# A change to a kernel

A Trainium2 kernel in raw Bass. Each change is traced through the code before it is run; then its result is given, and at the end why.

## The kernel

This version passes the check below. Parts that the changes do not touch are left out, as marked.

~~~python
from contextlib import ExitStack
import numpy as np
import concourse.bass as bass
from concourse import mybir
ALU = mybir.AluOpType
ACT = mybir.ActivationFunctionType
F32 = mybir.dt.float32
I32 = mybir.dt.int32
BF16 = mybir.dt.bfloat16
AX = mybir.AxisListType.X
T = 4096
NB, S = 16, 256
TW = 512
NT = T // TW
C = 8
NC = S // C
EARLY = [
    ("wk", 128), ("wq", 128), ("wv", 128), ("wout", 128), ("f1", 512), ("f2", 512),
    ("q1", 128), ("k1", 128), ("v1", 128), ("o1", 128), ("w11", 256), ("w12", 256),
    ("gw1", 4), ("dw1", 64), ("dw2", 1),
]
WEIGHTS = [
# ... lines 23 to 26 left out
BIASES = [
# ... lines 28 to 35 left out
CONSTS = [
# ... lines 37 to 41 left out
ECONSTS = [("sel", 1024), ("dq", 256), ("dk", 256)]
def offsets(table):
    at, n = {}, 0
    for name, w in table:
        at[name] = (n, w)
        n += w
    return at, n
WAT, NW = offsets(WEIGHTS)
EAT, NE = offsets(EARLY + ECONSTS)
BAT, NBI = offsets(BIASES)
CAT, NCO = offsets(CONSTS)
def constants():
# ... lines 54 to 82 left out
    c["desc"] = np.tile(8.0 - np.arange(8), (128, 1))
    c["par"] = (p[:, None] // 64 == (p[None, :] // C) % 2)
    c["i40"] = np.tile(np.arange(40)[None, :], (128, 1))
    c["pcol"] = p[:, None]
    c["colr"] = np.tile(np.concatenate([(p // 8) % 4 == r for r in range(4)])[None, :], (128, 1))
    c["colr"] = np.tile(c["colr"], 1)
    return {n: np.asarray(a, np.float32) for n, a in c.items()}
class Eng:
    def __init__(self, sem):
        self.sem, self.n, self.items = sem, 0, []
    def __call__(self, fn, *waits):
        self.items.append((fn, flat(waits), True))
        self.n += 1
        return (self.sem, self.n)
    def chain(self, fn, *waits):
        return self(fn, (self.sem, self.n), *waits)
    def last(self):
        return (self.sem, self.n)
    def dma(self, fn, tok, *waits):
        self.items.append((lambda e: fn(e).then_inc(tok[0], 16), flat(waits), False))
    def play(self, eng):
        seen = {}
        for fn, waits, counted in self.items:
            for sem, v in waits:
                if v > seen.get(id(sem), 0):
                    eng.wait_ge(sem, v)
                    seen[id(sem)] = v
            r = fn(eng)
            if counted:
                r.then_inc(self.sem, 1)
def flat(waits):
    out = []
    for w in waits:
        if isinstance(w, list):
            out += flat(w)
        elif w is not None:
            out.append(w)
    return out
class Ring:
    def __init__(self, ids):
        self.idle = [(k, []) for k in ids]
        self.n = len(self.idle)
    def get(self):
        return self.idle.pop(0)
    def free(self, k, *toks):
        self.idle.append((k, list(toks)))
    def reset(self):
        assert len(self.idle) == self.n
        self.idle = [(k, []) for k, _ in sorted(self.idle)]
def pipe(gens, depth):
    gens = iter(gens)
    live = []
    while True:
        if len(live) < depth:
            g = next(gens, None)
            if g is not None:
                live.append(g)
        if not live:
            return
        for g in list(live):
            if next(g, 1) is not None:
                live.remove(g)
def program(nc, xT, early, wts, bia, con, m1, m2, m3, outT):
    with ExitStack() as ctx:
        def sb(name, shape, dt=F32):
            return ctx.enter_context(nc.sbuf_tensor(name, shape, dt))
        def sem(name):
            return ctx.enter_context(nc.semaphore(name))
        A, V, G, P, SP = (Eng(sem("s_" + n)) for n in ("act", "dve", "pool", "pe", "sp"))
        BIG = [sb(f"big{i}", [128, T]) for i in range(8)]
        WT = sb("wt", [128, NW])
        BI = sb("bi", [128, NBI])
        CO = sb("co", [128, NCO])
        MW = sb("mw", [128, 8192])
        TMP = sb("tmp", [128, 9, TW])
        SM = sb("sm", [128, 1100])
        PS = ctx.enter_context(nc.psum_tensor("ps", [128, 8, 512], F32))
        def W(n, a=0, b=None):
            if n in EAT:
                o, w = EAT[n]
                return MW[:, 2048 + o + a:2048 + o + (w if b is None else b)]
            o, w = WAT[n]
            return WT[:, o + a:o + (w if b is None else b)]
        def B(n, a=0, b=None):
            o, w = BAT[n]
            return BI[:, o + a:o + (w if b is None else b)]
        def K(n, a=0, b=None):
            if n in EAT:
                return W(n, a, b)
            o, w = CAT[n]
            return CO[:, o + a:o + (w if b is None else b)]
        smat = [0]
        def small(n):
            a = smat[0]
            smat[0] += n
            assert smat[0] <= 1100
            return SM[:, a:a + n]
        PB = Ring(range(8))
        TB = Ring(range(9))
        RST = small(32)
        RR = Ring(range(8))
        def mm(out, lhsT, rhs, start=True, stop=True):
            return lambda e: e.matmul(out, lhsT, rhs, start=start, stop=stop)
        def mms(*fs):
            def go(e):
                for f in fs:
                    r = f(e)
                return r
            return go
        def act(out, in_, f, scale=1.0, bias=None, **kw):
            if f == ACT.Copy:
                return lambda e: e.activation(out, in_, f, scale=scale, **kw)
            return lambda e: e.activation(out, in_, f, bias=K("zero")[0:out.shape[0], :] if bias is None else bias,
                                          scale=scale, **kw)
        def tt(out, a, b, op):
            return lambda e: e.tensor_tensor(out, a, b, op)
        def ts(out, a, s1, s2, op0, op1=None):
            if op1 is None:
                return lambda e: e.tensor_scalar(out, a, s1, None, op0)
            return lambda e: e.tensor_scalar(out, a, s1, s2, op0, op1)
        def stt(out, a, s, b, op0, op1):
            return lambda e: e.scalar_tensor_tensor(out=out, in0=a, scalar=s, in1=b, op0=op0, op1=op1)
        def ttr(out, a, b, acc):
            return lambda e: e.tensor_tensor_reduce(out, a, b, 1.0, 0.0, ALU.mult, ALU.add, acc)
        def red(out, a, op=ALU.add):
            return lambda e: e.tensor_reduce(out, a, AX, op)
        def rcp(out, a):
            return lambda e: e.reciprocal(out, a)
        def tr(out, a):
            n = a.shape[0]
            return lambda e: e.transpose(out, a, K("ident")[0:n, 0:n])
        def cp(out, a):
            return lambda e: e.tensor_copy(out, a)
        MU, AD, SU, MX, MN = ALU.mult, ALU.add, ALU.subtract, ALU.max, ALU.min
        def bar():
            toks = [e.last() for e in (A, V, G, P)]
            for e in (A, V, G, P):
                e.items.append((lambda eng: None, toks, False))
            for r in (PB, TB, RR):
                r.reset()
            return toks
        def sl(t):
            return slice(t * TW, (t + 1) * TW)
        s_x, s_w, s_c, s_m1, s_m2, s_m3 = (sem(n) for n in ("d_x", "d_w", "d_c", "d_m1", "d_m2", "d_m3"))
        X = BIG[1]
# ... lines 228 to 235 left out
        def rstd_gen(sq, k, eps, mean, res, floor=None, n=TW):
# ... lines 237 to 254 left out
            res.append((b, p))
        def ln_gen(src, dst, t, eps=None, gb=None, rms=False, wait=()):
            s = sl(t)
            if not rms:
                b, w = PB.get()
                p = P(mm(PS[:, b, :], K("mean"), src[:, s]), w, *wait)
                yield
                v = V(tt(dst[:, s], src[:, s], PS[:, b, :], SU), p)
# ... lines 263 to 279 left out
            if gb is not None and len(gb) == 2:
                yield
                A(act(dst[:, s], dst[:, s], ACT.Identity, bias=gb[1]), v)
        def lin_gen(t, dst, w, src, f, bias=None, scale=1.0):
            b, wt = PB.get()
            p = P(mm(PS[:, b, :], w, src[:, sl(t)]), wt)
            yield
            a = A(act(dst[:, sl(t)], PS[:, b, :], f, bias=bias, scale=scale), p)
            PB.free(b, a)
        def ffn_gen(t, src, w1, b1, nh, func, w2, fin):
            bo, wo = PB.get()
            hs = []
# ... lines 292 to 310 left out
        pipe((ln_gen(X, XN, t) for t in range(NT)), 4)
        bar()
        pipe((ln_gen(XN, XR, t, eps=K("eps6"), gb=[B("nw")], rms=True) for t in range(NT)), 4)
# ... lines 314 to 332 left out
        pipe([g for t in range(NT) for g in (phi_gen(t, KB, W("wk"), EK), phi_gen(t, Q, W("wq")),
                                              lin_gen(t, VT, W("wv"), XR, ACT.Copy))], 4)
        qs = small(8)
# ... lines 336 to 346 left out
        RND = 12582912.0
# ... lines 348 to 354 left out
        def fin0(t):
            def f(b, p):
                V(stt(X[:, sl(t)], PS[:, b, :], B("f2b"), X[:, sl(t)], AD, AD), p)
                return V.chain(tt(X[:, sl(t)], X[:, sl(t)], XN[:, sl(t)], AD))
            return f
        pipe((ffn_gen(t, XN, lambda j: W("f1", 128 * j, 128 * j + 128), lambda j: B("f1b", j, j + 1), 4, ACT.Relu,
                      lambda j: W("f2", 128 * j, 128 * j + 128), fin0(t)) for t in range(NT)), 2)
        bar()
        def cv(buf, c, r=slice(0, 128)):
            return buf[r, 128 * c:128 * c + 128]
        U = BIG[7]
        Mst = U[:, 0:1024].rearrange("p (a d) -> p a d", a=8)
        Mun = U[:, 1024:2048].rearrange("p (a d) -> p a d", a=8)
        EKBL = U[:, 2048:3072].rearrange("p (a h f) -> p a h f", a=8, h=2)
        RT = [U[:, 3072:3776].rearrange("p (j x) -> p j x", j=8), TMP[:, 0:2, :].rearrange("p a n -> p (a n)")[:, 0:704]
              .rearrange("p (j x) -> p j x", j=8)]
        EXP = TMP[:, 2:4, :].rearrange("p a n -> p (a n)")[:, 0:704].rearrange("p (j x) -> p j x", j=8)
# ... lines 372 to 377 left out
        SC = [TMP[:, 6 + i, :] for i in range(2)]
# ... lines 379 to 381 left out
        KEM = [XN[:, 256 * i:256 * i + 256].rearrange("p (k n) -> p k n", k=2) for i in range(2)]
        def sv(i):
            o = SC[i]
            return dict(ek=o[:, 0:64], kap=o[:, 64:65], eb=o[:, 65:66], vs=o[:, 66:67], c=o[:, 67:68],
                        G=o[:, 68:92], e1=o[:, 92:172], rep=o[:, 172:252], B=o[:, 252:260], F=o[:, 260:268],
                        x=o[:, 268:356], t8=o[:, 356:364], kapn=o[:, 364:365], nB=o[:, 365:373],
                        K3=o[:, 373:400], C2=o[:, 400:424], d8=o[:, 424:432], u8=o[:, 432:440])
        st = small(64)
# ... lines 390 to 412 left out
        def outer(a, n, b, m):
            return (a.rearrange("p (x y) -> p x y", y=1).broadcast_to((128, n, m)),
                    b.rearrange("p (x y) -> p x y", x=1).broadcast_to((128, n, m)))
# ... lines 416 to 518 left out
        for _ in prep(0):
# ... lines 520 to 522 left out
        P_, q_ = Pst, qst
# ... lines 524 to 662 left out
        pipe((mo_gen(b_) for b_ in range(NB)), 4)
        bar()
        X = BIG[0]
        XG, XA, QF, KF, YF = BIG[2], BIG[3], BIG[4], BIG[5], BIG[6]
        XN = BIG[1]
        pipe((ln_gen(X, XN, t) for t in range(NT)), 4)
# ... lines 669 to 673 left out
        gsc = small(32)
        def group_norm(src, dst, g_, b_):
            for n in range(NB):
                V.chain(lambda e, n=n: e.bn_stats(bst, src[:, n * S:(n + 1) * S]))
# ... lines 678 to 715 left out
        pipe([g for t in range(NT) for g in (qk_gen(t, W("q1"), QF, "dq"), qk_gen(t, W("k1"), KF, "dk"))], 3)
        bar()
        AB = BIG[7]
        KM = [AB[:, 1024 * i:1024 * i + 1024].rearrange("p (r n) -> p r n", r=4) for i in range(2)]
        VM = [AB[:, 2048 + 1024 * i:3072 + 1024 * i].rearrange("p (a r n) -> p a r n", a=2, r=4) for i in range(2)]
        KT_ = [BIG[6][:, 256 * i:256 * i + 256].rearrange("p (a n) -> p a n", a=2) for i in range(2)]
        VTK = [BIG[6][:, 512 + 256 * i:768 + 256 * i].rearrange("p (a n) -> p a n", a=2) for i in range(2)]
        SBD = [BIG[6][:, 1024 + 128 * i:1152 + 128 * i] for i in range(2)]
        YT = [BIG[6][:, 1280 + 256 * i:1536 + 256 * i] for i in range(2)]
        S1 = [BIG[6][:, 1792 + 1024 * i:2816 + 1024 * i].rearrange("p (a r n) -> p a r n", a=2, r=4) for i in range(2)]
        setfree = [[], []]
# ... lines 727 to 789 left out
        pipe((ret_gen(n) for n in range(NB)), 2)
        bar()
        group_norm(XA, XG, B("fg1"), B("fb1"))
        def fin1(t):
            def f(b, p):
                v = V(stt(X[:, sl(t)], PS[:, b, :], B("b12"), X[:, sl(t)], AD, AD), p)
                return V.chain(tt(X[:, sl(t)], X[:, sl(t)], XA[:, sl(t)], AD))
            return f
# ... lines 798 to 800 left out
        R = [BIG[7][:, 256 * i:256 * i + 256] for i in range(8)]
        def r3(ap, n):
            return ap[:, 0:32 * n].rearrange("p (b e) -> p b e", e=n)
        def bc(ap, n):
            return ap.rearrange("p (b e) -> p b e", e=1).broadcast_to((128, 32, n))
        def logits(wt, n, bias, dst):
            p = P(mms(*[mm(PS[:, 0, n * k:n * k + n], XN[:, 128 * k:128 * k + 128], wt) for k in range(32)]))
            if bias is None:
                V.chain(cp(dst[:, 0:32 * n], PS[:, 0, 0:32 * n]), p)
            else:
                V.chain(tt(r3(dst, n), r3(PS[:, 0, :], n),
                           bias.rearrange("p (b e) -> p b e", b=1).broadcast_to((128, 32, n)), AD), p)
        def softmax8(lg, n, tmp):
            m, z = small(32), small(32)
            V.chain(red(m, r3(lg, n), MX))
            V.chain(tt(r3(lg, n), r3(lg, n), bc(m, n), SU))
            a = A(act(lg[:, 0:32 * n], lg[:, 0:32 * n], ACT.Exp), V.last())
            V.chain(red(z, r3(lg, n)), a)
            V.chain(rcp(z, z))
            V.chain(tt(r3(lg, n), r3(lg, n), bc(z, n), MU))
        def moe(n, nh, w1, b1, func, w2, b2, wtok, waits):
            def gen(t, e_):
                b, w = PB.get()
# ... lines 824 to 829 left out
                PB.free(b, a0)
                def fin(bo, p):
                    v = V(stt(TMP[:, kb, :], PS[:, bo, :], b2(e_), TMP[:, kb, :], AD, MU), p, a0)
                    v2 = V.chain(tt(X[:, sl(t)], X[:, sl(t)], TMP[:, kb, :], AD))
                    TB.free(kb, v2)
                    return v
# ... lines 836 to 890 left out
        pipe((ln_gen(X, XN, t) for t in range(NT)), 4)
# ... lines 892 to 894 left out
        def xt_gen(k, dst):
            b, w = PB.get()
            p = P(mms(*[tr(PS[:, b, 128 * j:128 * j + 128], XN[:, 128 * (k + j):128 * (k + j) + 128])
                        for j in range(4)]), w)
            yield
            a = A(act(dst[:, 128 * k:128 * k + 512], PS[:, b, :], ACT.Copy), p)
            PB.free(b, a)
        pipe((xt_gen(4 * k, XT) for k in range(8)), 2)
        bar()
        d_idx = nc.dram_tensor("d_idx", (4096,), mybir.dt.uint32).ap()
        d_xt = nc.dram_tensor("d_xt", (4096, 136), F32).ap()
        d_acc = nc.dram_tensor("d_acc", (4096, 128), F32).ap()
        d_xs = nc.dram_tensor("d_xs", (5120, 128), F32).ap()
        d_ys = nc.dram_tensor("d_ys", (5120, 128), F32).ap()
# ... lines 909 to 913 left out
        IX = small(32).bitcast(mybir.dt.uint32)
        def views(a, n, b, m):
            return (a[:, 0:n].rearrange("p (x y) -> p x y", y=1).broadcast_to((128, n, m)),
                    b.rearrange("p (x y) -> p x y", x=1).broadcast_to((128, n, m)))
# ... lines 918 to 922 left out
        V.chain(lambda e: e.memset(thr, 0.0))
        def b32(ap):
            return ap.rearrange("p (b e) -> p b e", b=1).broadcast_to((128, 32, 8))
        for bit in range(29, -1, -1):
# ... lines 927 to 934 left out
        def prefix(m, out, tmp):
            p = P(mms(mm(PS[:, 0, 0:256], K("lt"), m), mm(PS[:, 0, 256:512], K("one"), m)), V.last())
            V.chain(cp(tmp, PS[:, 0, 256:512]), p)
            x, y = tmp, out
            for sh in (1, 2, 4, 8, 16):
                V.chain(cp(y[:, 0:8 * sh], x[:, 0:8 * sh]))
                V.chain(tt(y[:, 8 * sh:256], x[:, 8 * sh:256], x[:, 0:256 - 8 * sh], AD))
                x, y = y, x
            V.chain(tt(x, x, PS[:, 0, 256:512], SU))
            V.chain(tt(out, x, PS[:, 0, 0:256], AD))
# ... lines 945 to 961 left out
        OH = BIG[4][:, :].bitcast(BF16).rearrange("p (x n) -> p x n", n=32)
        OL = BIG[5][:, :].bitcast(BF16).rearrange("p (x v n) -> p x v n", v=2, n=16)
        V.chain(tt(OH, *views(ph, 256, K("i40", 0, 32), 32), ALU.is_equal))
        LO = BIG[6][:, 0:2048].bitcast(BF16).rearrange("p (x n) -> p x n", n=16)
# ... lines 966 to 975 left out
        IDX = BIG[6][:, 2048:2048 + 32].bitcast(mybir.dt.uint32).rearrange("p (h l) -> p h l", h=2)
# ... lines 977 to 1006 left out
        def gx(e_):
            return BIG[3][:, 544 * e_:544 * e_ + 544] if e_ < 7 else BIG[7][:, 0:544]
        def experts2():
            YO = [BIG[5][:, 512 * i:512 * i + 512] for i in range(8)]
            def gen(e_):
# ... lines 1012 to 1035 left out
                kk, aa = hs[3]
                p = P(mm(PS[:, bo, :], MW[:, 4096 + 512 * e_ + 384:4096 + 512 * e_ + 512], TMP[:, kk, :],
                         start=False, stop=True), aa)
                TB.free(kk, p)
                yield
                k, w = TB.get()
                a = A(act(TMP[:, k, :], PS[:, bo, :], ACT.Identity, bias=B("m2b2", e_, e_ + 1)), p, w)
                yield
                p = P(mms(*[tr(PS[:, bo, 128 * q:128 * q + 128], TMP[:, k, 128 * q:128 * q + 128]) for q in range(4)]), a)
                TB.free(k, p)
                yield
                for q in range(4):
                    v = V(ts(YO[e_][:, 128 * q:128 * q + 128], PS[:, bo, 128 * q:128 * q + 128],
                             gx(e_)[:, 136 * q + 128 + e_:136 * q + 129 + e_], None, MU), p)
                PB.free(bo, v)
                before = (s_s[e_ - 1], 64) if e_ else (s_z, 64)
                for q in range(4):
                    c = 4 * e_ + q
                    src = YO[e_][:, 128 * q:128 * q + 128]
                    G.dma(lambda e, src=src, c=c: e.indirect_dma_start(
                        d_acc, bass.IndirectOffsetOnAxis(ap=IX[:, c:c + 1], axis=0), src, None, compute_op=AD),
                        (s_s[e_], 0), v, before)
            pipe((gen(e_) for e_ in range(8)), 2)
            s_a = sem("d_a")
            SP.dma(lambda e: e.dma_start(BIG[6][:, :].rearrange("p (b d) -> p b d", b=32),
                                         d_acc.rearrange("(b p) d -> p b d", p=128)), (s_a, 16), (s_s[7], 64), bar())
            for k in range(8):
                b, w = PB.get()
                p = P(mms(*[tr(PS[:, b, 128 * q:128 * q + 128], BIG[6][:, 512 * k + 128 * q:512 * k + 128 * q + 128])
                            for q in range(4)]), w, (s_a, 16))
                v = V(tt(X[:, 512 * k:512 * k + 512], X[:, 512 * k:512 * k + 512], PS[:, b, :], AD), p)
                PB.free(b, v)
        XP = DG[0:32, 0:2048].rearrange("p (b d) -> p b d", b=16)
        for q_ in range(4):
            b, w = PB.get()
            p = P(mms(*[tr(PS[0:32, b, 128 * j:128 * j + 128],
                           XN[:, 256 * (4 * q_ + j) + 96:256 * (4 * q_ + j) + 128]) for j in range(4)]), w)
            a = A(act(XP[:, 4 * q_:4 * q_ + 4, :], PS[0:32, b, :].rearrange("p (b d) -> p b d", b=4), ACT.Copy), p)
            PB.free(b, a)
        bar()
        wm, wz = small(32), small(32)
        SCL = 128 ** -0.5
        def win_gen(k):
            half = k % 2
            nk = 160 if half else 128
            q0 = 128 * k
            b, w = PB.get()
            p = P(mm(PS[:, b, 0:nk], XN[:, q0:q0 + 128], XN[:, q0 + 128 - nk:q0 + 128]), w)
            yield
            kt, w = TB.get()
            sc_ = TMP[:, kt, 0:nk]
            v = V(stt(sc_, PS[:, b, 0:nk], SCL, K("band") if half else K("band0"), MU, AD), p, w)
            PB.free(b, v)
            v = V.chain(red(wm[:, k:k + 1], sc_, MX))
            v = V.chain(ts(wm[:, k:k + 1], wm[:, k:k + 1], -1.0, None, MU))
            yield
            a = A(act(sc_, sc_, ACT.Exp, bias=wm[:, k:k + 1], accum_out=wz[:, k:k + 1]), v)
            yield
            v = V(rcp(wz[:, k:k + 1], wz[:, k:k + 1]), a)
            v = V.chain(ts(sc_, sc_, wz[:, k:k + 1], None, MU))
            yield
            b, w = PB.get()
            fs = [tr(PS[:, b, 0:128], sc_[:, nk - 128:nk])]
            if half:
                fs.append(tr(PS[0:32, b, 128:256], sc_[:, 0:32]))
            p = P(mms(*fs), v, w)
            yield
            a = A(act(TMP[:, kt, 256:384], PS[:, b, 0:128], ACT.Copy), p)
            if half:
                a = A(act(TMP[0:32, kt, 384:512], PS[0:32, b, 128:256], ACT.Copy), p)
            yield
            fs = [mm(PS[:, b, 256:384], XT3[:, k, :], TMP[:, kt, 256:384], stop=not half)]
            if half:
                fs.append(mm(PS[:, b, 256:384], XP[:, k // 2, :], TMP[0:32, kt, 384:512], start=False))
            p = P(mms(*fs), a)
            TB.free(kt, p)
            yield
            v = V(tt(X1[:, q0:q0 + 128], PS[:, b, 256:384], XN[:, q0:q0 + 128], AD), p)
            PB.free(b, v)
        pipe((win_gen(k) for k in range(32)), 4)
        bar()
        pipe((ln_gen(X1, X1, t, gb=[B("g21"), B("be21")]) for t in range(NT)), 4)
        bar()
        def kn_gen(src, dst, n0, n):
            k, w = TB.get()
            a = A(act(TMP[:, k, 0:n], src[:, n0:n0 + n], ACT.Square), w)
            yield
            res = []
            yield from rstd_gen(a, k, None, False, res, 1e-12, n)
            b, p = res[0]
            v = V(tt(dst[:, n0:n0 + n], src[:, n0:n0 + n], PS[:, b, 0:n], MU), p)
            PB.free(b, v)
        pk = small(50)
# ... lines 1129 to 1131 left out
        bim = small(1)
        V(tt(bim, B("memb"), B("bi"), SU))
        bar()
        DF = DG
        def mem_gen(kn, kp, h1, h2, df, n0, n):
            s = slice(n0, n0 + n)
            b, w = PB.get()
            p = P(mm(PS[:, b, 0:n], W("wi"), kn[:, s]), w)
            yield
            k, w = TB.get()
            a = A(act(TMP[:, k, 0:n], PS[:, b, 0:n], ACT.Identity, bias=B("bi")), p, w)
            PB.free(b, a)
            yield
            b, w = PB.get()
            p = P(mm(PS[:, b, 0:n], W("wl1"), TMP[:, k, 0:n]), a, w)
            yield
            k2, w = TB.get()
            a = A(act(TMP[:, k2, 0:n], PS[:, b, 0:n], ACT.Silu, bias=B("bl1")), p, w)
            PB.free(b, a)
            yield
            b, w = PB.get()
            p = P(mm(PS[:, b, 0:n], W("wl2"), TMP[:, k2, 0:n]), a, w)
            TB.free(k2, p)
            yield
            a = A(act(h2[:, s], PS[:, b, 0:n], ACT.Silu, bias=B("bl2")), p)
            PB.free(b, a)
            yield
            b, w = PB.get()
            p = P(mm(PS[:, b, 0:n], W("memT"), h2[:, s]), a, w)
            yield
            v = V(stt(df[:, s], PS[:, b, 0:n], B("memb"), TMP[:, k, 0:n], AD, SU), p)
            PB.free(b, v)
            TB.free(k, v)
# ... lines 1165 to 1169 left out
        PB = Ring(range(7))
        def gr_gen(k, n, h2, df):
            s = slice(128 * k, 128 * k + n)
            b, w = PB.get()
            p = P(mms(tr(PS[0:n, b, 0:128], h2[:, s]),
                      tr(PS[0:n, b, 128:256], df[:, s])), w)
            yield
            kt, w = TB.get()
            a = A(act(TMP[0:n, kt, 0:256], PS[0:n, b, 0:256], ACT.Copy), p, w)
            PB.free(b, a)
            yield
            last = n != 128
            p = P(mm(PS[:, 7, 0:128], TMP[0:n, kt, 0:128], TMP[0:n, kt, 128:256], start=(k == 0 and not last), stop=last), a)
            TB.free(kt, p)
        pipe([gr_gen(k, 128, H2, DF) for k in range(32)] + [gr_gen(0, 10, ph2, pdf)], 3)
        wnew = TMP[:, 8, 0:128]
# ... lines 1186 to 1192 left out
        PB = Ring(range(8))
        TB = Ring(range(8))
        MO = KN
        def mo2_gen(t):
# ... lines 1197 to 1200 left out
            k, w = TB.get()
            a = A(act(TMP[:, k, :], PS[:, b, :], ACT.Identity, bias=B("memb")), p, w)
            PB.free(b, a)
            yield
            b, w = PB.get()
            p = P(mm(PS[:, b, :], W("wo2"), TMP[:, k, :]), a, w)
            yield
            a = A(act(MO[:, s], PS[:, b, :], ACT.Identity, bias=B("bo2")), p)
            PB.free(b, a)
            yield
# ... lines 1211 to 1213 left out
            yield
            a = A(act(TMP[:, k, :], PS[:, b, :], ACT.Sigmoid, bias=B("bg")), p)
            PB.free(b, a)
            yield
            v = V(tt(DG[:, s], X1[:, s], MO[:, s], SU), a)
            v = V.chain(tt(DG[:, s], DG[:, s], TMP[:, k, :], MU))
            TB.free(k, v)
# ... lines 1221 to 1223 left out
        pipe((mo2_gen(t) for t in range(NT)), 3)
        bar()
        TB = Ring(range(9))
        X2 = DG
        pipe((ln_gen(DG, X2, t, gb=[B("g22"), B("be22")]) for t in range(NT)), 4)
        bar()
        def fin2(t):
            def f(b, p):
                return V(stt(H1[:, sl(t)], PS[:, b, :], B("b22"), X2[:, sl(t)], AD, AD), p)
            return f
# ... lines 1234 to 1236 left out
        pipe((ln_gen(H1, H1, t, gb=[B("g23"), B("be23")]) for t in range(NT)), 4)
        bar()
        fetch2()
        def fin2s(t):
            def f(b, p):
                v = V(stt(X[:, sl(t)], PS[:, b, :], B("bs2"), X[:, sl(t)], AD, AD), p)
                return V.chain(tt(X[:, sl(t)], X[:, sl(t)], H1[:, sl(t)], AD))
            return f
# ... lines 1245 to 1248 left out
        mw_free = bar()
        SP.dma(lambda e: e.dma_start(MW[:, :], m3), (s_m3, 16), mw_free, (s_m2, 16))
        pipe((ln_gen(X, XN, t) for t in range(NT)), 4)
        bar()
        XU = BIG[5]
# ... lines 1254 to 1259 left out
        p3 = r3(R[0], 8)
        V.chain(red(m, p3, MX))
        V.chain(tt(p3, p3, bc(m, 8), ALU.is_equal))
        V.chain(tt(p3, p3, K("desc").rearrange("p (b e) -> p b e", b=1).broadcast_to((128, 32, 8)), MU))
        V.chain(red(m, p3, MX))
        V.chain(tt(p3, p3, bc(m, 8), ALU.is_equal))
        SCR = BIG[7][:, 3072:4096]
# ... lines 1267 to 1269 left out
        EXI, IXP = SCR[:, 600:640].bitcast(I32), IX
        V.chain(red(cnt, R[0].rearrange("p (b e) -> p e b", e=8)))
        p = P(mm(PS[:, 1, 0:8], K("one"), cnt), V.last())
        V.chain(ts(e1, PS[:, 1, 0:8], 127.0, None, AD), p)
        V.chain(cp(nt.bitcast(I32), e1))
        V.chain(ts(e1.bitcast(I32), nt.bitcast(I32), 7, None, ALU.arith_shift_right))
        V.chain(cp(nt, e1.bitcast(I32)))
        V.chain(cp(e1, nt))
        x, y = e1, e2
        for sh in (1, 2, 4):
            V.chain(cp(y[:, 0:sh], x[:, 0:sh]))
            V.chain(tt(y[:, sh:8], x[:, sh:8], x[:, 0:8 - sh], AD))
            x, y = y, x
        pre, tot = R[1], R[2]
        prefix(R[0], pre, tot)
        V.chain(tt(y, x, nt, SU))
        V.chain(ts(y, y, 128.0, None, MU))
        V.chain(tt(r3(pre, 8), r3(pre, 8), b32(y), AD))
        V.chain(tt(pre, pre, R[0], MU))
        V.chain(red(m, r3(pre, 8)))
        vix = V.chain(cp(IXP, m))
        for k in range(32):
            G.dma(lambda e, k=k: e.indirect_dma_start(
                d_xs, bass.IndirectOffsetOnAxis(ap=IXP[:, k:k + 1], axis=0), XU3[:, k, :], None),
                (s_sx, 0), vix, A.last(), (s_zx, 80))
        V.chain(tt(oh, *views(K("i40"), 40, x, 8), ALU.is_ge))
        V.chain(red(expf, oh))
        V.chain(ts(expf, expf, 7.0, None, MN))
        V.chain(cp(EXI, expf))
        V.chain(tt(oh, *views(expf, 40, K("i40", 0, 8), 8), ALU.is_equal))
        V.chain(ts(ohT, expf, K("pcol"), None, ALU.is_equal))
        pr4 = TMP[:, 0:3, :].rearrange("p a n -> p (a n)")[:, 0:1280].rearrange("p (i j e) -> p i j e", j=4, e=8)
        V.chain(tt(pr4, oh.rearrange("p i (j e) -> p i j e", j=1).broadcast_to((128, 40, 4, 8)),
                   B("m3b1").rearrange("p (i e j) -> p i j e", i=1, e=8).broadcast_to((128, 40, 4, 8)), MU))
        V.chain(red(b1t, pr4))
        bar()
        XSA, XSB = BIG[6], BIG[7][:, 2048:3072]
        xs3 = d_xs.rearrange("(i p) d -> p i d", p=128)
        ys3 = d_ys.rearrange("(i p) d -> p i d", p=128)
        def tile(i):
            return XSA[:, 128 * i:128 * i + 128] if i < 32 else XSB[:, 128 * (i - 32):128 * (i - 31)]
        for g_ in range(5):
            sbv = (XSA[:, 1024 * g_:1024 * g_ + 1024] if g_ < 4 else XSB).rearrange("p (i d) -> p i d", i=8)
            SP.dma(lambda e, g_=g_, sbv=sbv: e.dma_start(sbv, xs3[:, 8 * g_:8 * g_ + 8, :]), (s_lx[g_], 16), (s_sx, 512))
        QF, KF, VF, CF = BIG[2], BIG[3], BIG[4], BIG[5]
        pipe([g for t in range(NT) for g in (lin_gen(t, QF, W("qkv", 0, 128), XN, ACT.Identity, bias=B("bqkv", 0, 1)),
                                              lin_gen(t, KF, W("qkv", 128, 256), XN, ACT.Identity, bias=B("bqkv", 1, 2)))], 4)
        VF3 = VF[:, :].rearrange("p (b d) -> p b d", b=32)
        def v3_gen(k):
            b, w = PB.get()
            p = P(mms(*[mm(PS[:, b, 128 * j:128 * j + 128], XN[:, 128 * (k + j):128 * (k + j) + 128], W("qkv", 256, 384))
                        for j in range(4)]), w)
            yield
            v = V(tt(VF3[:, k:k + 4, :], PS[:, b, :].rearrange("p (b d) -> p b d", b=4),
                     B("bv3").rearrange("p (b d) -> p b d", b=1).broadcast_to((128, 4, 128)), AD), p)
            PB.free(b, v)
        pipe((v3_gen(4 * k) for k in range(8)), 2)
        bar()
        def e3_gen(i):
            b, w = PB.get()
            p = P(tr(PS[:, b, 0:128], tile(i)), w, (s_lx[i // 8], 16), (s_m3, 16))
            yield
            k, w = TB.get()
            a = A(act(TMP[:, k, 0:128], PS[:, b, 0:128], ACT.Copy), p, w)
            yield
            def first(e, k=k, b=b):
                x = e.value_load(EXI[0:1, i:i + 1], min_val=0, max_val=7)
                return e.matmul(PS[:, b, :], TMP[:, k, 0:128], MW[:, bass.ds(x * 512, 512)], start=True, stop=True)
            p = P(first, a)
            TB.free(k, p)
            yield
            k, w = TB.get()
            v = V(cp(TMP[:, k, :], PS[:, b, :]), p, w)
            yield
            p = P(mms(*[tr(PS[:, b, 128 * j:128 * j + 128], TMP[:, k, 128 * j:128 * j + 128]) for j in range(4)]), v)
            yield
            for j in range(4):
                if j % 4 == 3:
                    v = V(ts(TMP[:, k, 384:512], PS[:, b, 384:512], b1t[:, i, 3:4], 0.0, AD, MX), p, a)
                else:
                    a = A(act(TMP[:, k, 128 * j:128 * j + 128], PS[:, b, 128 * j:128 * j + 128], ACT.Relu,
                              bias=b1t[:, i, j:j + 1]), p)
            PB.free(b, a, v)
            yield
            b, w = PB.get()
            def second(e, k=k, b=b):
                x = e.value_load(EXI[0:1, i:i + 1], min_val=0, max_val=7)
                e.matmul(PS[:, b, 0:128], ohT[:, i:i + 1].broadcast_to((128, 128)), W("b2r"), start=True, stop=False)
                for j in range(4):
                    r = e.matmul(PS[:, b, 0:128], TMP[:, k, 128 * j:128 * j + 128],
                                 MW[:, bass.ds(x * 512 + (4096 + 128 * j), 128)], start=False, stop=(j == 3))
                return r
            p = P(second, a, v, w)
            TB.free(k, p)
            yield
            v = V(cp(tile(i), PS[:, b, 0:128]), p)
            PB.free(b, v)
            if i % 8 == 7:
                g_ = i // 8
                sbv = (XSA[:, 1024 * g_:1024 * g_ + 1024] if g_ < 4 else XSB).rearrange("p (i d) -> p i d", i=8)
                SP.dma(lambda e: e.dma_start(ys3[:, 8 * g_:8 * g_ + 8, :], sbv), (s_wy, 16 * g_ + 16), v)
        pipe((e3_gen(i) for i in range(40)), 4)
        for e_ in (A, V, G, P):
            e_.items.append((lambda eng: None, [(s_wy, 80)], False))
        bar()
        YG = BIG[1][:, :].rearrange("p (b d) -> p b d", b=32)
        def y3_gather(k):
            G.dma(lambda e: e.indirect_dma_start(
                YG[:, k, :], None, d_ys, bass.IndirectOffsetOnAxis(ap=IXP[:, k:k + 1], axis=0)), (s_gy, 0), (s_wy, 80))
        EN = CF
        esum = small(8)
        def en_gen(t):
            k, w = TB.get()
            a = A(act(TMP[:, k, :], QF[:, sl(t)], ACT.Square), w)
            yield
            b, w = PB.get()
            p = P(mm(PS[:, b, :], K("s8"), TMP[:, k, :]), a, w)
            TB.free(k, p)
            yield
            a = A(act(EN[:, sl(t)], PS[:, b, :], ACT.Sqrt, accum_out=esum[:, t:t + 1]), p)
            PB.free(b, a)
        pipe((en_gen(t) for t in range(NT)), 3)
        bar()
        et = small(2)
        V(red(et[:, 0:1], esum))
        p = P(mm(PS[:, 0, 0:1], K("one"), et[:, 0:1]), V.last())
        V(ts(et[:, 1:2], PS[:, 0, 0:1], 0.1 / (128.0 * T), None, MU), p)
        V.chain(ts(EN[:, :], EN[:, :], et[:, 1:2], None, ALU.is_gt))
        V.chain(tt(KF[:, :], KF[:, :], EN[:, :], MU))
        bar()
        ISQ = float(np.float32(1.0) / np.sqrt(np.float32(8.0)))
        QM = [BIG[6][:, 1024 * i:1024 * i + 1024].rearrange("p (r n) -> p r n", r=4) for i in range(2)]
        VM = [BIG[6][:, 2048 + 1024 * i:3072 + 1024 * i].rearrange("p (a r n) -> p a r n", a=2, r=4) for i in range(2)]
        PP = [BIG[7][:, 512 * i:512 * i + 512].rearrange("p (a n) -> p a n", a=2) for i in range(8)]
        PTT = [BIG[5][:, 512 * i:512 * i + 512].rearrange("p (a n) -> p a n", a=2) for i in range(8)]
        prg = Ring(range(8))
        ptr = Ring(range(8))
        mxr = Ring(range(8))
        mx = small(16)
        ZZ = [small(32) for _ in range(2)]
        setfree = [[], []]
        con_ = {}
        def at_gen(n, h_):
            i = n % 2
            c0 = n * S
            g_, r = h_ // 4, h_ % 4
            r32 = slice(32 * g_, 32 * g_ + 32)
            if h_ == 0:
                w0 = setfree[i]
                vq = [V(ts(QM[i][:, q, :], QF[:, c0:c0 + S], K("rm", q, q + 1), None, MU), w0) for q in range(4)]
                gv = [G(tt(VM[i][:, h], VF3[:, 2 * n + h, :].rearrange("p (r n) -> p r n", r=1).broadcast_to((128, 4, 128)),
                           K("colr").rearrange("p (r n) -> p r n", r=4), MU), w0) for h in range(2)]
                y3_gather(2 * n)
                y3_gather(2 * n + 1)
                con_[n] = (vq, gv, w0) + PB.get()
            vq, gv, w0, bo, wo = con_[n]
            b, w = PB.get()
            p = P(mms(*[mm(PS[:, b, 256 * h:256 * h + 256], QM[i][r32, r, 128 * h:128 * h + 128],
                           KF[r32, c0:c0 + S]) for h in range(2)]), vq, w)
            yield
            m_, wm_ = mxr.get()
            mm_ = mx[:, 2 * m_:2 * m_ + 2]
            v = V(red(mm_, PS[:, b, :].rearrange("p (h n) -> p h n", h=2), MX), p, wm_)
            v = V.chain(ts(mm_, mm_, -ISQ, None, MU))
            yield
            kp, wp = prg.get()
            for h in range(2):
                a = A(act(PP[kp][:, h, :], PS[:, b, 256 * h:256 * h + 256], ACT.Exp, scale=ISQ,
                          bias=mm_[:, h:h + 1], accum_out=ZZ[i][:, 16 * h + h_:16 * h + h_ + 1]), v, wp, w0)
            mxr.free(m_, a)
            PB.free(b, a)
            yield
            b, w = PB.get()
            p = P(mms(*[tr(PS[:, b, 256 * jh + 128 * ih:256 * jh + 128 * ih + 128],
                           PP[kp][:, ih, 128 * jh:128 * jh + 128]) for jh in range(2) for ih in range(2)]), a, w)
            prg.free(kp, p)
            yield
            kt, wt = ptr.get()
            f = PTT[kt]
            if r % 2:
                a2 = A(act(f, PS[:, b, :].rearrange("p (a n) -> p a n", a=2), ACT.Copy), p, wt)
            else:
                a2 = V(cp(f, PS[:, b, :].rearrange("p (a n) -> p a n", a=2)), p, wt)
            PB.free(b, a2)
            yield
            py = P(mms(*[mm(PS[r32, bo, 0:256], VM[i][:, jh, r, r32], PTT[kt][:, jh, :],
                            start=(r == 0 and jh == 0), stop=(r == 3 and jh == 1)) for jh in range(2)]), a2, gv, wo)
            ptr.free(kt, py)
            if h_ < 15:
                return
            yield
            k2, w2 = TB.get()
            v = V(rcp(ZZ[i], ZZ[i]), a)
            v = V.chain(cp(TMP[:, k2, 0:256].rearrange("p (a d) -> p a d", d=8),
                           ZZ[i].rearrange("p (a d) -> p a d", d=1).broadcast_to((128, 32, 8))), w2)
            k, w = TB.get()
            a = A(act(TMP[:, k, 0:256], PS[:, bo, 0:256], ACT.Copy), py, w)
            p = P(mms(*[mm(PS[:, bo, 128 * h:128 * h + 128], TMP[:, k2, 128 * h:128 * h + 128], K("ident"))
                        for h in range(2)]), v, a)
            TB.free(k2, p)
            yield
            v = V(tt(TMP[:, k, 0:256], TMP[:, k, 0:256], PS[:, bo, 0:256], MU), p)
            yield
            p = P(mm(PS[:, bo, 0:256], W("w3o"), TMP[:, k, 0:256]), v)
            TB.free(k, p)
            yield
            v = V(stt(X[:, c0:c0 + S], PS[:, bo, 0:256], B("bo3"), X[:, c0:c0 + S], AD, AD), p)
            PB.free(bo, v)
            setfree[i] = [v, py, p]
        pipe((at_gen(n, h_) for n in range(NB) for h_ in range(16)), 6)
        bar()
        for k in range(8):
            b, w = PB.get()
            p = P(mms(*[tr(PS[:, b, 128 * q:128 * q + 128], YG[:, 4 * k + q, :]) for q in range(4)]), w, (s_gy, 512))
            v = V(tt(X[:, 512 * k:512 * k + 512], X[:, 512 * k:512 * k + 512], PS[:, b, :], AD), p)
            PB.free(b, v)
        done = bar()
        s_o = sem("d_o")
        SP.dma(lambda e: e.dma_start(outT, X[:, :]), (s_o, 16), done)
        SP.items.append((lambda eng: None, [(s_o, 16)], False))
        block = ctx.enter_context(nc.Block())
        @block.sync
        def _(e):
            SP.play(e)
        @block.scalar
        def _(e):
            A.play(e)
        @block.vector
        def _(e):
            V.play(e)
        @block.gpsimd
        def _(e):
            G.play(e)
        @block.tensor
        def _(e):
            P.play(e)
def kernel(**inp):
    import concourse.bacc as bacc
    from concourse.bass_utils import run_bass_kernel_spmd as run
    f = {k: np.asarray(v) for k, v in inp.items()}
    def pad(a):
        out = np.zeros((128, a.shape[1]), np.float32)
        out[:a.shape[0]] = a
        return out
    def blocks(a):
        n = a.shape[0] // 128
        return a.reshape(n, 128, a.shape[1]).transpose(1, 0, 2).reshape(128, -1)
    def col(a):
        return a.reshape(-1, 128).T
    def row(a):
        return np.broadcast_to(a.reshape(1, -1), (128, a.size))
    L0, L1, L2, L3 = "L0_attn_", "L1_attn_", "L2_attn_", "L3_attn_"
    w = dict(
        wk=np.concatenate([f[L0 + "Wk"].T] * 2, 1), wq=np.concatenate([f[L0 + "Wq"].T] * 2, 1), wv=f[L0 + "Wv"].T,
        wout=f[L0 + "Wout"].T, f1=f["L0_ffn_W1"].T, f2=blocks(f["L0_ffn_W2"].T),
        q1=f[L1 + "qw"].T, k1=f[L1 + "kw"].T, v1=f[L1 + "vw"].T, o1=f[L1 + "ow"].T, w11=f[L1 + "w1"].T,
        w12=blocks(f[L1 + "w2"].T), gw1=f["L1_ffn_gate_w"], dw1=f["L1_ffn_dp_w1"], dw2=pad(f["L1_ffn_dp_w2"]),
        wi=f[L2 + "Wi"].T, wl1=f[L2 + "Wl1"].T, wl2=f[L2 + "Wl2"].T, memT=f[L2 + "mem_W"].T, wo2=f[L2 + "Wo"].T,
        wg=blocks(f[L2 + "Wg"].T), w21=f[L2 + "W1"].T, w22=blocks(f[L2 + "W2"].T), gw2=f["L2_ffn_gate"],
        ws1=f["L2_ffn_Ws1"], ws2=blocks(f["L2_ffn_Ws2"]), pT=f[L2 + "P"].T,
        qkv=f[L3 + "w_qkv"].T, w3o=f[L3 + "w_out"].T, gw3=f["L3_ffn_gate_w"],
        b2r=pad(f["L3_ffn_b2"]))
    b = dict(
# ... lines 1533 to 1538 left out
        memb=col(f[L2 + "mem_b"]), bi=col(f[L2 + "bi"]), bl1=col(f[L2 + "bl1"]), bl2=col(f[L2 + "bl2"]),
        bo2=col(f[L2 + "bo"]), fgate=row(f[L2 + "fgate"]), lrate=row(f[L2 + "lrate"]), bg=col(f[L2 + "bg"]),
        b21=col(f[L2 + "b1"]), b22=col(f[L2 + "b2"]), g21=col(f[L2 + "g1"]), be21=col(f[L2 + "be1"]),
        g22=col(f[L2 + "g2"]), be22=col(f[L2 + "be2"]), g23=col(f[L2 + "g3"]), be23=col(f[L2 + "be3"]),
# ... lines 1543 to 1545 left out
        gb3=row(f["L3_ffn_gate_b"]), bv3=row(f[L3 + "b_qkv"][256:384]))
    def moe(w1, w2):
        e = w1.shape[0]
        return np.concatenate([w1.transpose(1, 0, 2).reshape(128, -1),
                               w2.reshape(e, -1, 128, 128).transpose(2, 0, 1, 3).reshape(128, -1)], 1)
    c = constants()
    arrays = {
        "xT": f["L0_attn_x"].reshape(NB, NC, C, 128).transpose(3, 1, 0, 2).reshape(128, T),
        "early": np.concatenate([w[n] for n, _ in EARLY] + [c[n] for n, _ in ECONSTS], 1),
        "wts": np.concatenate([w[n] for n, _ in WEIGHTS], 1),
# ... lines 1556 to 1563 left out
    args = [nc.dram_tensor(k, v.shape, F32, kind="ExternalInput").ap() for k, v in arrays.items()]
    args.append(nc.dram_tensor("outT", (128, T), F32, kind="ExternalOutput").ap())
    program(nc, *args)
    r = run(nc, [arrays], core_ids=[0])
    return np.ascontiguousarray(r.results[0]["outT"].T).reshape(NB, S, 128)
~~~

## The check

Each version is built for the chip and then run in the instruction-level simulator with its race detector on. The run must end, and the outputs must be finite and agree with the reference within bounds. A version can fail by a data race, a semaphore race, a deadlock, NaN or inf, wrong values, a read of memory that it has not written, or a refusal by the build. The simulator fills memory that was never written with NaN and refuses most reads of bytes that still belong to an earlier tile.

## Change 1, to the kernel above

~~~diff
--- before.py
+++ after.py
@@ -1398,85 +1398,142 @@
         V.chain(tt(KF[:, :], KF[:, :], EN[:, :], MU))
         bar()
         ISQ = float(np.float32(1.0) / np.sqrt(np.float32(8.0)))
-        QM = [BIG[6][:, 1024 * i:1024 * i + 1024].rearrange("p (r n) -> p r n", r=4) for i in range(2)]
-        VM = [BIG[6][:, 2048 + 1024 * i:3072 + 1024 * i].rearrange("p (a r n) -> p a r n", a=2, r=4) for i in range(2)]
-        PP = [BIG[7][:, 512 * i:512 * i + 512].rearrange("p (a n) -> p a n", a=2) for i in range(8)]
-        PTT = [BIG[5][:, 512 * i:512 * i + 512].rearrange("p (a n) -> p a n", a=2) for i in range(8)]
-        prg = Ring(range(8))
+        def half(buf, i):
+            return buf[:, 2048 * i:2048 * i + 2048].bitcast(BF16).rearrange("p (h n) -> p h n", h=16)
+        sets = [(half(MW, 0), half(MW, 1)), (half(MW, 2), half(MW, 3)), (half(BIG[5], 0), half(BIG[5], 1))]
+        PTT = [BIG[6][:, 512 * i:512 * i + 512].rearrange("p (a n) -> p a n", a=2) for i in range(8)]
+        AT = BIG[7]
+        PQ = [[AT[:, 768 * i + 384 * j:768 * i + 384 * j + 384].bitcast(BF16).rearrange("p (a n) -> p a n", a=3)
+               for j in range(2)] for i in range(2)]
+        V9 = [AT[:, 1536 + 288 * i:1824 + 288 * i].rearrange("p (a h d) -> p a h d", a=2, d=9) for i in range(2)]
+        RES = AT[:, 2112:2368]
+        M3 = [AT[:, 2368 + 128 * i:2496 + 128 * i].bitcast(BF16) for i in range(2)]
+        MXB = [AT[:, 2624 + 48 * i:2672 + 48 * i].bitcast(BF16).rearrange("p (a k h) -> p a k h", a=2, h=16)
+               for i in range(2)]
+        MX_ = [AT[:, 2720 + 32 * i:2752 + 32 * i].rearrange("p (a h) -> p a h", a=2) for i in range(2)]
+        MXR = AT[:, 2784:2816].rearrange("p (a h) -> p a h", a=2)
+        IDB = AT[:, 2816:2880].bitcast(BF16)
+        ZR = [AT[:, 2880 + 32 * i:2912 + 32 * i].rearrange("p (a h) -> p a h", a=2) for i in range(2)]
+        d_pt = nc.dram_tensor("d_pt", (NB, 2, 3, 128, 256), BF16).ap()
+        d_mr = nc.dram_tensor("d_mr", (NB, 48, 256), BF16).ap()
+        s_pw, s_st, s_mw, s_mr = ([sem(f"d_{n_}{i}") for i in range(2)] for n_ in ("pw", "st", "mw", "mr"))
+        V(cp(IDB, K("ident")))
+        for q_, k_ in sets:
+            V(lambda e, k_=k_: e.memset(k_[32:64], 1.0))
+        for i in range(2):
+            V(lambda e, i=i: e.memset(V9[i], 1.0))
+        bar()
         ptr = Ring(range(8))
-        mxr = Ring(range(8))
-        mx = small(16)
-        ZZ = [small(32) for _ in range(2)]
-        setfree = [[], []]
-        con_ = {}
+        v9free, setdone, maxtok, bld = [[], []], {}, {}, {}
+        QROW = (0, 0, 0, 1, 1, 2)
+        KROW = (0, 1, 2, 0, 1, 0)
+        def build(n):
+            i, st_ = n % 2, sets[n % 3]
+            c0 = n * S
+            k_ = n // 2
+            for j, src in ((0, QF), (1, KF)):
+                x_ = src[:, c0:c0 + S]
+                pq = PQ[i][j]
+                G.chain(cp(pq[:, 0, :], x_), *([(s_pw[i], 32 * k_)] if k_ else []))
+                G.chain(tt(RES, x_, pq[:, 0, :], SU))
+                G.chain(cp(pq[:, 1, :], RES))
+                G.chain(tt(RES, RES, pq[:, 1, :], SU))
+                g = G.chain(cp(pq[:, 2, :], RES))
+                SP.dma(lambda e, j=j, pq=pq: e.dma_start(d_pt[n, j].rearrange("a p n -> p a n"), pq), (s_pw[i], 0), g)
+            for j, rows in ((0, QROW), (1, KROW)):
+                for t, part in enumerate(rows):
+                    SP.dma(lambda e, j=j, t=t, part=part: e.dma_start(
+                        st_[j][8 * t:8 * t + 8], d_pt[n, j, part].rearrange("(h d) n -> d h n", d=8)),
+                        (s_st[i], 0), (s_pw[i], 32 * k_ + 32), setdone.get(n - 3))
+            bld[n] = (s_st[i], 192 * k_ + 192)
+        def max_gen(n, h_):
+            i = n % 2
+            qs, ks = sets[n % 3]
+            b, w = PB.get()
+            p = P(mms(*[mm(PS[:, b, 256 * a_:256 * a_ + 256], qs[0:48, h_, 128 * a_:128 * a_ + 128], ks[0:48, h_, :])
+                        for a_ in range(2)]), bld[n], w)
+            yield
+            v = V(red(MX_[i][:, :, h_], PS[:, b, :].rearrange("p (h n) -> p h n", h=2), MX), p)
+            PB.free(b, v)
+            if h_ < 15:
+                return
+            yield
+            V.chain(ts(MX_[i], MX_[i], -1.0, None, MU))
+            V.chain(cp(MXB[i][:, :, 0, :], MX_[i]), maxtok.get(n - 2))
+            V.chain(tt(MXR, MX_[i], MXB[i][:, :, 0, :], SU))
+            V.chain(cp(MXB[i][:, :, 1, :], MXR))
+            V.chain(tt(MXR, MXR, MXB[i][:, :, 1, :], SU))
+            v = V.chain(cp(MXB[i][:, :, 2, :], MXR))
+            b, w = PB.get()
+            p = P(mms(*[mm(PS[0:48, b, 128 * a_:128 * a_ + 128], MXB[i][:, a_].rearrange("p k h -> p (k h)"), IDB)
+                        for a_ in range(2)]), v, w)
+            yield
+            k_ = n // 2
+            v = V(cp(M3[i][0:48, :], PS[0:48, b, 0:256]), p, *([(s_mw[i], 16 * k_)] if k_ else []))
+            PB.free(b, v)
+            maxtok[n] = p
+            SP.dma(lambda e: e.dma_start(d_mr[n], M3[i][0:48, :]), (s_mw[i], 0), v)
+            SP.dma(lambda e: e.dma_start(qs[48:51].rearrange("p h n -> p (h n)"),
+                                         d_mr[n].rearrange("(k h) n -> k (h n)", k=3)),
+                   (s_mr[i], 0), (s_mw[i], 16 * k_ + 16))
         def at_gen(n, h_):
             i = n % 2
             c0 = n * S
-            g_, r = h_ // 4, h_ % 4
-            r32 = slice(32 * g_, 32 * g_ + 32)
+            qs, ks = sets[n % 3]
             if h_ == 0:
-                w0 = setfree[i]
-                vq = [V(ts(QM[i][:, q, :], QF[:, c0:c0 + S], K("rm", q, q + 1), None, MU), w0) for q in range(4)]
-                gv = [G(tt(VM[i][:, h], VF3[:, 2 * n + h, :].rearrange("p (r n) -> p r n", r=1).broadcast_to((128, 4, 128)),
-                           K("colr").rearrange("p (r n) -> p r n", r=4), MU), w0) for h in range(2)]
+                if n + 2 < NB:
+                    build(n + 2)
                 y3_gather(2 * n)
                 y3_gather(2 * n + 1)
-                con_[n] = (vq, gv, w0) + PB.get()
-            vq, gv, w0, bo, wo = con_[n]
-            b, w = PB.get()
-            p = P(mms(*[mm(PS[:, b, 256 * h:256 * h + 256], QM[i][r32, r, 128 * h:128 * h + 128],
-                           KF[r32, c0:c0 + S]) for h in range(2)]), vq, w)
-            yield
-            m_, wm_ = mxr.get()
-            mm_ = mx[:, 2 * m_:2 * m_ + 2]
-            v = V(red(mm_, PS[:, b, :].rearrange("p (h n) -> p h n", h=2), MX), p, wm_)
-            v = V.chain(ts(mm_, mm_, -ISQ, None, MU))
-            yield
-            kp, wp = prg.get()
-            for h in range(2):
-                a = A(act(PP[kp][:, h, :], PS[:, b, 256 * h:256 * h + 256], ACT.Exp, scale=ISQ,
-                          bias=mm_[:, h:h + 1], accum_out=ZZ[i][:, 16 * h + h_:16 * h + h_ + 1]), v, wp, w0)
-            mxr.free(m_, a)
+                g = G(cp(V9[i][:, :, :, 0:8], VF3[:, 2 * n:2 * n + 2, :].rearrange("p a (h d) -> p a h d", d=8)), v9free[i])
+                con_[n] = (g,) + PB.get()
+            g, bo, wo = con_[n]
+            b, w = PB.get()
+            p = P(mms(*[mm(PS[:, b, 256 * jh:256 * jh + 256], ks[0:51, h_, 128 * jh:128 * jh + 128], qs[0:51, h_, :])
+                        for jh in range(2)]), (s_mr[i], 16 * (n // 2) + 16), w)
+            yield
+            kt, wt = ptr.get()
+            a = A(act(PTT[kt], PS[:, b, :].rearrange("p (a n) -> p a n", a=2), ACT.Exp, scale=ISQ), p, wt)
             PB.free(b, a)
             yield
-            b, w = PB.get()
-            p = P(mms(*[tr(PS[:, b, 256 * jh + 128 * ih:256 * jh + 128 * ih + 128],
-                           PP[kp][:, ih, 128 * jh:128 * jh + 128]) for jh in range(2) for ih in range(2)]), a, w)
-            prg.free(kp, p)
-            yield
-            kt, wt = ptr.get()
-            f = PTT[kt]
-            if r % 2:
-                a2 = A(act(f, PS[:, b, :].rearrange("p (a n) -> p a n", a=2), ACT.Copy), p, wt)
-            else:
-                a2 = V(cp(f, PS[:, b, :].rearrange("p (a n) -> p a n", a=2)), p, wt)
-            PB.free(b, a2)
-            yield
-            py = P(mms(*[mm(PS[r32, bo, 0:256], VM[i][:, jh, r, r32], PTT[kt][:, jh, :],
-                            start=(r == 0 and jh == 0), stop=(r == 3 and jh == 1)) for jh in range(2)]), a2, gv, wo)
+            py = P(mms(*[mm(PS[:, bo, 144 * ih + 9 * h_:144 * ih + 9 * h_ + 9], PTT[kt][:, jh, 128 * ih:128 * ih + 128],
+                            V9[i][:, jh, h_, :], start=(jh == 0), stop=(jh == 1)) for ih in range(2) for jh in range(2)]),
+                   a, g, wo)
             ptr.free(kt, py)
             if h_ < 15:
                 return
-            yield
-            k2, w2 = TB.get()
-            v = V(rcp(ZZ[i], ZZ[i]), a)
-            v = V.chain(cp(TMP[:, k2, 0:256].rearrange("p (a d) -> p a d", d=8),
-                           ZZ[i].rearrange("p (a d) -> p a d", d=1).broadcast_to((128, 32, 8))), w2)
+            v9free[i] = [py]
+            setdone[n] = py
+            yield
+            c9 = PS[:, bo, 0:288].rearrange("p (a h d) -> p a h d", a=2, d=9)
+            v = V(rcp(ZR[i], c9[:, :, :, 8]), py)
             k, w = TB.get()
-            a = A(act(TMP[:, k, 0:256], PS[:, bo, 0:256], ACT.Copy), py, w)
-            p = P(mms(*[mm(PS[:, bo, 128 * h:128 * h + 128], TMP[:, k2, 128 * h:128 * h + 128], K("ident"))
-                        for h in range(2)]), v, a)
-            TB.free(k2, p)
-            yield
-            v = V(tt(TMP[:, k, 0:256], TMP[:, k, 0:256], PS[:, bo, 0:256], MU), p)
-            yield
-            p = P(mm(PS[:, bo, 0:256], W("w3o"), TMP[:, k, 0:256]), v)
+            c8 = TMP[:, k, 0:256].rearrange("p (a h d) -> p a h d", a=2, d=8)
+            v = V.chain(tt(c8, c9[:, :, :, 0:8],
+                           ZR[i].rearrange("p a (h d) -> p a h d", d=1).broadcast_to((128, 2, 16, 8)), MU), w)
+            yield
+            p = P(mms(*[tr(PS[:, bo, 128 * a_:128 * a_ + 128], TMP[:, k, 128 * a_:128 * a_ + 128]) for a_ in range(2)]), v)
+            yield
+            a = A(act(TMP[:, k, 256:512], PS[:, bo, 0:256], ACT.Copy), p)
+            yield
+            p = P(mm(PS[:, bo, 0:256], W("w3o"), TMP[:, k, 256:512]), a)
             TB.free(k, p)
             yield
             v = V(stt(X[:, c0:c0 + S], PS[:, bo, 0:256], B("bo3"), X[:, c0:c0 + S], AD, AD), p)
             PB.free(bo, v)
-            setfree[i] = [v, py, p]
-        pipe((at_gen(n, h_) for n in range(NB) for h_ in range(16)), 6)
+        con_ = {}
+        build(0)
+        build(1)
+        def order():
+            for h_ in range(16):
+                yield max_gen(0, h_)
+            for n in range(NB):
+                for h_ in range(16):
+                    yield at_gen(n, h_)
+                    if n + 1 < NB and h_ < 8:
+                        yield max_gen(n + 1, 2 * h_)
+                        yield max_gen(n + 1, 2 * h_ + 1)
+        pipe(order(), 6)
         bar()
         for k in range(8):
             b, w = PB.get()
~~~

### Trace

1. Hunks in order.
   - The QM/VM/PP buffers go. New are `sets` (three q/k bf16 pairs over MW and BIG[5]), PTT on BIG[6], and PQ, V9, RES, M3, MXB, MX_, MXR, IDB and ZR on BIG[7].
   - DRAM `d_pt` and `d_mr` are added, with semaphores s_pw, s_st, s_mw and s_mr, one per parity.
   - Memsets put 1.0 in `k_[32:64]` and V9, followed by `bar()`.
   - `build(n)` makes a three-way bf16 split on G and spreads it by SP DMAs into `sets[n % 3]`.
   - `max_gen` computes row maxima and writes them to q rows 48:51.
   - `at_gen` is rewritten; `order()` interleaves the generators at depth 6.

2. Are the views legal and disjoint? `half` takes 2048 fp32 words, or 4096 bf16 = 16×256. MW has four such halves and BIG[5] two. In BIG[7], PQ ends at 1536, V9 at 2112, RES at 2368, M3 at 2624, MXB at 2720, MX_ at 2784, MXR at 2816, IDB at 2880 and ZR at 2944. These lie below 4096 without overlap.

3. Are the older contents dead? MW served `first`/`second` on P, BIG[5] was EN, and BIG[6]/BIG[7] held expert tiles whose stores were awaited by `(s_wy, 80)`. Barriers on A, V, G and P follow. SP is not in `bar()`, but its first `d_pt` DMA waits on `g`, and G passed the barrier after the memsets. The spread DMA waits for that DMA through s_pw. The chain closes.

4. Are all 51 contracted rows written? Row groups t=0..5 cover 0..47. K rows 48..50 are 1.0 by `k_[32:64]`, starting at partition 32; the DMA overwrites only 32..47 of that range. Q rows 48..50 come from `d_mr`, and `at_gen` waits `(s_mr[i], 16 * (n // 2) + 16)`. Nothing unwritten is read there.

5. Can P block itself? `max_gen(0, 15)` issues scores in round R and its MXB matmuls in round R+1. `at_gen(0, 0)` enters in R+1 behind it in `live`, so its wait on s_mr follows the MXB matmuls on P. The remaining work for s_mr[0] is on V and SP. SP has build(2) ahead of mw0, and build(2) waits only on G and DMA counts. No cycle appears.

6. PSUM output: 288 columns of `bo` in one bank, with 32 groups each opened and closed before the next. The Trainium skill's PSUM page says `first_mm` clears bits and not data, so closed groups survive. This is sound.

7. V9 reuse: the copy for n waits on `v9free[i]`, set in the third step of `at_gen(n-2, 15)`. That is about a whole batch of rounds before `at_gen(n, 0)`, so the token exists when it is read.

8. Does the same hold for `setdone`? `build(n)` evaluates `setdone.get(n - 3)` while the Python program is being recorded. `build(n + 2)` is called in the first step of `at_gen(n, 0)`, hence it asks for `setdone[n-1]`. That entry is made by `setdone[n] = py` in `at_gen(n-1, 15)`, after two `yield`s, in its third step.

9. Rounds of `pipe`: each round appends at most one generator, then steps every live one. For h_ ≥ 8 no max_gen is interleaved, and each at_gen below head 15 lives three rounds, so about three are live, below depth 6.
   - Round R: `at_gen(0, 15)` is appended and does step 1 (scores).
   - Round R+1: it does step 2 (Exp). `at_gen(1, 0)` is appended and does step 1, calling `build(3)`. `setdone.get(0)` returns None.
   - Round R+2: step 3 emits `py` and sets `setdone[0]`, one round too late.
   `flat` drops None silently, so the 12 spread DMAs of build(3) carry only `(s_pw[1], 64)`.

10. Does another path order build(3) after batch 0? It writes `sets[0]`, rows 0..47 of q and k, which `at_gen(0, 0..15)` reads as `ks[0:51, ...]` and `qs[0:51, ...]`.
    - The G chain of build(3) waits `(s_pw[1], 32)` from build(1). Earlier G items are build(0..2), the V9 copy for n=0 and gathers, none waiting on the P reads of batch 0.
    - SP before build(3) holds mw1/mr1, which wait on V after `max_gen(1, 15)`. That generator follows `at_gen(0, 7)` in `order()`, so it orders at most the earlier heads.
    - Heads near 15 have no edge: their score matmuls and the DMA writes are unordered. The fault repeats for a middle trip, n=7 (build(9) writes the set of batch 6), and the last build, n=13 (build(15) writes the set of batch 12).

11. Semaphore counts: s_pw rises 32 per build and SP waits for 32k+32 before the next pair. s_mw and s_mr carry one DMA per trip, each ordered behind the former wait. s_st carries twelve: `bld[0]` is 192 on s_st[0], while build(2) also increments s_st[0] and is ordered behind neither a wait for build(0)'s counts on s_st[0] nor P's wait. The Trainium skill's DMA page says completion is not FIFO per issuing engine and warns of exactly such shared counts. On strict reading this is a second fault, open to a semaphore report before build(3). Whether the detector treats one SP queue as ordered is not shown.

12. Of the removed waits, `setfree`, `wp` and `w0` went with QM, VM, PP and ZZ. ZR reuse two batches later is on V alone, behind V's own `V.chain` waits in between, and M3 waits on s_mw.

13. Weighing: the missing `setdone` token is certain, as recording order fixes it, and SP is free to overwrite `sets[0]` while P still reads late heads. The s_st sharing comes earlier but depends on how DMA increments on one queue are ordered. The forecast is a data race between the spread DMAs and the score matmuls, with a semaphore race as second choice.

Verdict before the run: it fails with a data race (chance of passing: 6 in 100).

### Result

The version failed with a semaphore race.

~~~text
SemaphoreRace: SP (I-144) increments semaphore 143:d_st0 from 192 to 208 and is not ordered after PE (I-28795)'s wait for it >= 192, which can be met by SP (I-110) (incremented it to 16), SP (I-111) (incremented it to 32), SP (I-112) (incremented it to 48), SP (I-113) (incremented it to 64), SP (I-114) (incremented it to 80), SP (I-115) (incremented it to 96), SP (I-116) (incremented it to 112), SP (I-117) (incremented it to 128), SP (I-118) (incremented it to 144), SP (I-119) (incremented it to 160), SP (I-120) (incremented it to 176), SP (I-121) (incremented it to 192) and also by SP (I-111) (incremented it to 32), SP (I-112) (incremented it to 48), SP (I-113) (incremented it to 64), SP (I-114) (incremented it to 80), SP (I-115) (incremented it to 96), SP (I-116) (incremented it to 112), SP (I-117) (incremented it to 128), SP (I-118) (incremented it to 144), SP (I-119) (incremented it 
~~~

## Trying a fix

Step 11 found it: in the message, cut at its end, PE's wait counts I-110 to I-121 (192), and I-144 raises d_st0 to 208 unordered. SP must await the older landing before adding more. Steps 8 to 10 found the lost `setdone` token; recording `build` at head 1 supplies it.

~~~diff
--- before.py
+++ after.py
@@ -1445,5 +1445,6 @@
                     SP.dma(lambda e, j=j, t=t, part=part: e.dma_start(
                         st_[j][8 * t:8 * t + 8], d_pt[n, j, part].rearrange("(h d) n -> d h n", d=8)),
-                        (s_st[i], 0), (s_pw[i], 32 * k_ + 32), setdone.get(n - 3))
+                        (s_st[i], 0), (s_pw[i], 32 * k_ + 32), (s_st[i], 192 * k_),
+                        setdone[n - 3] if n > 2 else None)
             bld[n] = (s_st[i], 192 * k_ + 192)
         def max_gen(n, h_):
@@ -1481,7 +1482,7 @@
             c0 = n * S
             qs, ks = sets[n % 3]
+            if h_ == 1 and n + 2 < NB:
+                build(n + 2)
             if h_ == 0:
-                if n + 2 < NB:
-                    build(n + 2)
                 y3_gather(2 * n)
                 y3_gather(2 * n + 1)
~~~

SP now sees all 192 counts of the former same-parity build before it adds to them. `at_gen(n, 1)` starts at least four rounds after `at_gen(n - 1, 15)`, whose third step sets the token, so `setdone[n - 3]` exists. The new waits look only at DMAs already issued and at matmuls ahead on P, so a deadlock looks unlikely. The remaining risk is a second fault in the mw/mr path or in values, never reached so far. Chance of passing: 82 in 100.

The patched version deadlocked.

~~~text
DeadlockException: Deadlock detected!
simulate(): machine quiescent with 30 timeline(s) still parked — deadlock:
  core 0 I-140: parked on SemWait { wait: SyncWait { sync_type: semaphore, id: 101, ant_name: Some("s_dve"), wait_mode: sem_ge_imm, wait_value: Some(6061), wait_reg: None }, receive_overhead_ns: 0 }
  core 0 I-15777: parked on SemWait { wait: SyncWait { sync_type: semaphore, id: 103, ant_name: Some("s_pe"), wait_mode: sem_ge_imm, wait_value: Some(2043), wait_reg: None }, receive_overhead_ns: 7 }
  core 0 I-15779: parked on DeviceAcquire { device: Engine { engine: DVE, component: WAIT_STAGE }, role: OTHER, parts: DeviceParts { mask: 65535, mode: 0 } }
  core 0 I-15781: parked on DeviceAcquire { device: Engine { engine: DVE, component: WAIT_STAGE }, role: OTHER, parts: DeviceParts { mask: 65535, mode: 0 } }
[cut]
~~~

### A second try, on top of the first

The first fault is gone; a deadlock that it hid now shows. The message, cut, has SP I-140 waiting for s_dve 6061 and DVE I-15777 for s_pe 2043; likely `mw` for batch 0 and the copy into `M3[0]`. `max_gen(0, 15)` yields after the scores and after `red`, so its MXB matmuls come in its third round. `at_gen(0, 0)` is appended one round after it and records P's wait on `s_mr[0]` in the second. The matmuls stand behind that wait, and PE, DVE and SP wait in a ring. `order()` sets this off. The wait must be recorded after the whole of `max_gen(0, 15)`, so batch 0's maxima get their own `pipe` first. Later batches have eight heads between the two.

~~~diff
--- before.py
+++ after.py
@@ -1526,7 +1526,6 @@
         build(0)
         build(1)
+        pipe((max_gen(0, h_) for h_ in range(16)), 6)
         def order():
-            for h_ in range(16):
-                yield max_gen(0, h_)
             for n in range(NB):
                 for h_ in range(16):
~~~

With the separate `pipe`, the matmuls, the copy into `M3[0]` and both DMAs are recorded before `at_gen(0, 0)` waits. Every printed wait then counts only work recorded earlier, so no ring can close in these lines. Rings PB and TB are returned as before. What remains is a race or a wrong value in the attention part, which no run has reached past batch 0; that is the main weight against passing. Chance of passing: 80 in 100.

The patched version passed the check.

The pass confirms that the deadlock is gone and that the detector accepts the counts on `s_st`; the patched version was not run on a chip. The patch cures the faults. It gives up a little overlap: batch 0's maxima no longer interleave with `at_gen(0, 0)`, and each `build(n + 2)` starts a head later. The later `build` and `setdone[n - 3]` were tested together with the `s_st` wait.

Two statements in the tries are too strong. "SP must await the older landing": ordering the new increments after P's wait would also do. "after the whole of `max_gen(0, 15)`": recording P's wait after its third step, which holds the MXB matmuls, is enough.

## Why change 1 failed

Three rules decide the case. For a wait for at least a count, an increment beyond the target is safe when it is ordered after the wait, or after the increments that the wait counted. `build(2)` had neither order: its spreads waited for `(s_pw[i], 32 * k_ + 32)` and a `setdone` entry that is None, and neither leads back to P's wait or, for the detector, to the increments of `build(0)`.

An engine plays its items in the order of recording, so a wait recorded on an engine before work on that same engine which it needs blocks for good. And a token read from a dictionary while recording orders something only if it is already stored.

Before the change, batches handed buffers over by `setfree` and counts of compute engines, with no DMA writing the operands.

A chip would meet the deadlock as well, since P's order is fixed in the program. As for the shared count, the Trainium skill's DMA page reports waits that pass early, with stale data read, when in-flight DMAs share a semaphore.

The trace in hindsight. Step 13 went wrong. Step 11 had found the pair, `build(2)` incrementing `s_st[0]` behind neither a wait for the spreads' counts nor P's wait, and had placed it before `build(3)`. Step 13 then demoted it because it "depends on how DMA increments on one queue are ordered". That doubt falls away: the printed message takes the increments of the two builds, all on SP's queue, as unordered. Following `build(2)`'s waits through SP, G and `s_pw[0]` shows no P token newer than the last `bar()`.

Step 5 miscounted the rounds: it put the MXB matmuls in the round after the scores, where only `red` stands. The first run stopped at the semaphore race, and the run of the first try showed the deadlock.

Steps 8 to 10 hold by the code. That data race is a fault of its own, which no run reported. The patched version lacks it: `setdone[n - 3]` is indexed, so a missing token would fail while the program is recorded, and `build(n + 2)` moves to `h_ == 1`, after `at_gen(n - 1, 15)` has stored its token.

To carry over. When a prefetch reuses a DMA semaphore with cumulative targets, check that each later batch's increments are ordered after the consumer's wait on the earlier target, or after the increments which that wait counts. Rank such a gap by the first batch that reuses the semaphore, here `build(2)`. Where generators interleave, count their yields: a wait on an in-order engine has to be recorded after all the work on that engine which it needs.
